# Relative-position attention, multiplied by a routed expert gate, with residual

A Trainium2 kernel in Tile, and a series of changes to it. Each change is traced through the code, then its result is given.

The kernel normalises x, routes each token to one expert by its logits, scatters token rows into `xs_d`, and writes q, k and v to DRAM. An expert loop fills `ys_d`, from which `gate` later gathers rows. `_attention` then walks 128 chunks of 128 queries, four to a unit (32 units), and spreads scoring, band work, value accumulation and `finish` over the steps `k` of the chunk loop. TensorE fills PSUM tiles of the tags `sp`, `mp` and `av`; VectorE and ScalarE drain them, GpSimd masks and gates, and most DMAs go out on `nc.sync`. Tile's dependencies and slot counts order the engines under `tc.manual_schedule()`, and `attention(True)` repeats the pass with full maxima if a softmax sum grew too large.

## The inputs

The reference program's inputs, by name, type and shape:

~~~text
L0_attn_x: float32 [2, 2048, 256]
L0_attn_Wq: float32 [256, 256]
L0_attn_bq: float32 [256]
L0_attn_Wk: float32 [256, 256]
L0_attn_bk: float32 [256]
L0_attn_Wv: float32 [256, 256]
L0_attn_bv: float32 [256]
L0_attn_Wo: float32 [256, 256]
L0_attn_bo: float32 [256]
L0_attn_rel_k: float32 [257, 16]
L0_attn_rel_v: float32 [257, 16]
L0_ffn_W1: float32 [8, 256, 1024]
L0_ffn_W2: float32 [8, 1024, 256]
L0_ffn_Wg: float32 [256, 8]
L0_ffn_bg: float32 [8]
~~~

## The kernel

This version passes the check below.

~~~python
from contextlib import ExitStack
import concourse.bass as bass
import concourse.tile as tile
from concourse import mybir
from concourse._compat import with_exitstack
from concourse.masks import make_identity
F32 = mybir.dt.float32
I32 = mybir.dt.int32
AF = mybir.ActivationFunctionType
ALU = mybir.AluOpType
AX = mybir.AxisListType
PSUM = bass.MemoryType.PSUM
DRAM = bass.MemoryType.DRAM
P = 128
HEADS = 16
HD = 16
HG = 4
NG = HEADS // HG
ONE = 30
RIGHT = 31
SUM = 16
MASS = 17
VW = MASS + 1
LOW = -3.0e38
GREATEST = 1e20
EPS = 1e-5
TB = 512
TE = 256
@with_exitstack
def attn_moe_gate_kernel(
    ctx: ExitStack,
    tc: tile.TileContext,
    x: bass.AP,
    wq: bass.AP,
    wk: bass.AP,
    wv: bass.AP,
    wo: bass.AP,
    bq: bass.AP,
    bk: bass.AP,
    bv: bass.AP,
    bo: bass.AP,
    relk: bass.AP,
    relk_cols: bass.AP,
    ones_rows: bass.AP,
    relv: bass.AP,
    relv_ends: bass.AP,
    relv_cols: bass.AP,
    w1: bass.AP,
    w2: bass.AP,
    wg: bass.AP,
    bg: bass.AP,
    out: bass.AP,
):
    nc = tc.nc
    B, S, D = x.shape
    T = B * S
    E, _, H = w1.shape
    ND, NH, NT = D // P, H // P, T // P
    NC, NQ = S // P, S // TB
    CB = TB // P
    xf = x.flatten_outer_dims()
    of = out.flatten_outer_dims()
    const = ctx.enter_context(tc.tile_pool(name="const", bufs=1))
    dram = ctx.enter_context(tc.tile_pool(name="dram", bufs=1, space=DRAM))
    ident = const.tile([P, P], F32, name="ident")
    make_identity(nc, ident)
    eps_t = const.tile([P, 1], F32, name="eps_t")
    nc.vector.memset(eps_t, EPS)
    wg_t = const.tile([P, ND, E], F32, name="wg_t")
    nc.sync.dma_start(out=wg_t, in_=wg.rearrange("(k p) e -> p k e", p=P))
    bg_t = const.tile([P, E], F32, name="bg_t")
    nc.sync.dma_start(out=bg_t, in_=bg.partition_broadcast(P))
    rank = const.tile([P, E], F32, name="rank")
    for e in range(E):
        nc.vector.memset(rank[:, e : e + 1], float(E - e))
    def load(name, shape, src):
        t = const.tile(shape, F32, name=name)
        nc.gpsimd.dma_start(out=t, in_=src)
        return t
    wq_t = load("wq_t", [P, ND, D], wq.rearrange("(k p) m -> p k m", p=P))
    wk_t = load("wk_t", [P, ND, D], wk.rearrange("(k p) m -> p k m", p=P))
    wv_t = load("wv_t", [P, ND, D], wv.rearrange("(k p) m -> p k m", p=P))
    bq_t = load("bq_t", [P, ND], bq)
    bk_t = load("bk_t", [P, ND], bk)
    bvl = load("bvl", [P, HEADS, HD], bv.partition_broadcast(P))
    rkc = load("rkc", [P, 2], relk_cols)
    rve = load("rve", [P, 2, HD], relv_ends.partition_broadcast(P))
    NE = T // TE + E - 1
    AE = TE // P
    gate_d = dram.tile([P, NT * D], F32, name="gate_d")
    xs_d = dram.tile([NE * TE, D], F32, name="xs_d")
    ys_d = dram.tile([NE * TE, D], F32, name="ys_d")
    q_d = dram.tile([D, T], F32, name="q_d")
    qx_d = dram.tile([2 * HEADS, T], F32, name="qx_d")
    k_d = dram.tile([D, T], F32, name="k_d")
    v_d = dram.tile([B * NG * P, NC * HG * VW], F32, name="v_d")
    slot = const.tile([P, NT], I32, name="slot")
    expert = const.tile([P, NE], I32, name="expert")
    with (
        tc.tile_pool(name="ln", bufs=6) as lnp,
        tc.tile_pool(name="ln1", bufs=1) as ln1,
        tc.tile_pool(name="proj", bufs=2) as prp,
        tc.tile_pool(name="lnps", bufs=3, space=PSUM) as lnps,
        tc.tile_pool(name="lgps", bufs=1, space=PSUM) as lgps,
        tc.tile_pool(name="pps", bufs=4, space=PSUM) as pps,
    ):
        xnT = ln1.tile([P, ND, T], F32, name="xnT")
        xn = ln1.tile([P, NT, D], F32, name="xn")
        plog = lgps.tile([P, NT, E], F32, name="plog")
        for i in range(T // TB):
            xt = lnp.tile([P, CB, D], F32, name="xt")
            nc.sync.dma_start(
                out=xt, in_=xf[i * TB : (i + 1) * TB, :].rearrange("(c p) d -> p c d", p=P)
            )
            st = lnp.tile([P, CB, 6], F32, name="st")
            mv = lnp.tile([P, CB, 2], F32, name="mv")
            for c in range(CB):
                nc.vector.bn_stats(out=st[:, c, :], in_=xt[:, c, :])
                nc.vector.bn_aggr(out=mv[:, c, :], in_=st[:, c, :])
            sd = lnp.tile([P, CB], F32, name="sd")
            nc.scalar.activation(sd, mv[:, :, 1], AF.Sqrt, bias=eps_t)
            rs = lnp.tile([P, CB], F32, name="rs")
            nc.vector.reciprocal(rs, sd)
            for c in range(CB):
                nc.vector.tensor_scalar(
                    xn[:, i * CB + c, :],
                    xt[:, c, :],
                    mv[:, c, 0:1],
                    rs[:, c : c + 1],
                    ALU.subtract,
                    ALU.mult,
                )
            for k in range(ND):
                ps = lnps.tile([P, CB, P], F32, name="tps")
                for c in range(CB):
                    nc.tensor.transpose(ps[:, c, :], xn[:, i * CB + c, k * P : (k + 1) * P], ident)
                nc.scalar.copy(
                    xnT[:, k, i * TB : (i + 1) * TB], ps.rearrange("p c q -> p (c q)")
                )
            for c in range(CB):
                t = i * CB + c
                for k in range(ND):
                    nc.tensor.matmul(
                        plog[:, t, :],
                        lhsT=xnT[:, k, t * P : (t + 1) * P],
                        rhs=wg_t[:, k, :],
                        start=(k == 0),
                        stop=(k == ND - 1),
                    )
        zrow = ln1.tile([P, 2, D], F32, name="zrow")
        nc.gpsimd.memset(zrow, 0.0)
        for i in range(NE * TE // (2 * P)):
            nc.sync.dma_start(
                out=xs_d[i * 2 * P : (i + 1) * 2 * P, :].rearrange("(a p) d -> p a d", p=P), in_=zrow
            )
        lg = ln1.tile([P, NT, E], F32, name="lg")
        nc.vector.tensor_tensor(
            lg, plog, bg_t.unsqueeze(1).to_broadcast([P, NT, E]), ALU.add
        )
        top = ln1.tile([P, NT, 1], F32, name="top")
        nc.vector.tensor_reduce(top, lg, AX.X, ALU.max)
        key = ln1.tile([P, NT, E], F32, name="key")
        nc.vector.tensor_tensor(key, lg, top.to_broadcast([P, NT, E]), ALU.is_equal)
        nc.vector.tensor_tensor(
            key, key, rank.unsqueeze(1).to_broadcast([P, NT, E]), ALU.mult
        )
        top2 = ln1.tile([P, NT, 1], F32, name="top2")
        nc.vector.tensor_reduce(top2, key, AX.X, ALU.max)
        onehot = ln1.tile([P, NT, E], F32, name="onehot")
        nc.vector.tensor_tensor(onehot, key, top2.to_broadcast([P, NT, E]), ALU.is_equal)
        before = ln1.tile([P, P], F32, name="before")
        nc.gpsimd.memset(before, 1.0)
        nc.gpsimd.affine_select(
            out=before, in_=before, compare_op=ALU.is_ge, fill=0.0, base=-1,
            pattern=[[1, P]], channel_multiplier=-1,
        )
        ones = ln1.tile([P, P], F32, name="ones")
        nc.gpsimd.memset(ones, 1.0)
        flat = onehot.rearrange("p t e -> p (t e)")
        pr = lnps.tile([P, NT, E], F32, name="tps")
        nc.tensor.matmul(pr.rearrange("p t e -> p (t e)"), lhsT=before, rhs=flat, start=True, stop=True)
        pt = lnps.tile([P, NT, E], F32, name="tps")
        nc.tensor.matmul(pt.rearrange("p t e -> p (t e)"), lhsT=ones, rhs=flat, start=True, stop=True)
        tot = ln1.tile([P, NT, E], F32, name="tot")
        nc.vector.tensor_copy(tot, pt)
        run = tot
        step = 1
        while step < NT:
            nxt = ln1.tile([P, NT, E], F32, name=f"run{step}")
            nc.vector.tensor_copy(nxt[:, :step, :], run[:, :step, :])
            nc.vector.tensor_tensor(nxt[:, step:, :], run[:, step:, :], run[:, : NT - step, :], ALU.add)
            run, step = nxt, step * 2
        ni = ln1.tile([P, E], I32, name="ni")
        nc.vector.tensor_scalar(ni, run[:, NT - 1, :], float(TE - 1), None, ALU.add)
        bits = TE.bit_length() - 1
        nc.vector.tensor_scalar(ni, ni, bits, bits, ALU.arith_shift_right, ALU.logical_shift_left)
        ends = ln1.tile([P, E], F32, name="ends")
        nc.vector.tensor_copy(ends, ni)
        first = ln1.tile([P, E], F32, name="first")
        nc.vector.memset(first[:, 0:1], 0.0)
        for e in range(1, E):
            nc.vector.tensor_copy(first[:, e : e + 1], ends[:, e - 1 : e])
            nc.vector.tensor_tensor(
                ends[:, e : e + 1], ends[:, e : e + 1], ends[:, e - 1 : e], ALU.add
            )
        at = ln1.tile([P, NT, E], F32, name="at")
        nc.vector.tensor_tensor(at, run, tot, ALU.subtract)
        nc.vector.tensor_tensor(at, pr, at, ALU.add)
        nc.vector.tensor_tensor(at, at, first.unsqueeze(1).to_broadcast([P, NT, E]), ALU.add)
        nc.vector.tensor_tensor(at, at, onehot, ALU.mult)
        slotf = ln1.tile([P, NT, 1], F32, name="slotf")
        nc.vector.tensor_reduce(slotf, at, AX.X, ALU.add)
        nc.vector.tensor_copy(slot, slotf[:, :, 0])
        begin = ln1.tile([P, NE], F32, name="begin")
        nc.gpsimd.iota(
            begin, pattern=[[TE, NE]], base=0, channel_multiplier=0,
            allow_small_or_imprecise_dtypes=True,
        )
        over = ln1.tile([P, NE, E], F32, name="over")
        nc.vector.tensor_tensor(
            over,
            ends.unsqueeze(1).to_broadcast([P, NE, E]),
            begin.unsqueeze(2).to_broadcast([P, NE, E]),
            ALU.is_le,
        )
        expf = ln1.tile([P, NE, 1], F32, name="expf")
        nc.vector.tensor_reduce(expf, over, AX.X, ALU.add)
        nc.vector.tensor_scalar(expert, expf[:, :, 0], float(E - 1), None, ALU.min)
        scattered = []
        for t in range(NT):
            put = nc.gpsimd.indirect_dma_start(
                out=xs_d,
                out_offset=bass.IndirectOffsetOnAxis(ap=slot[:, t : t + 1], axis=0),
                in_=xn[:, t, :],
                in_offset=None,
            ).ins
            if scattered:
                tc.declare_no_dep(put, scattered[-1], reason="slots differ")
            scattered.append(put)
        nc.vector.tensor_scalar(bq_t, bq_t, HD**-0.5, None, ALU.mult)
        nc.vector.tensor_scalar(bk_t, bk_t, rkc[:, 0:1], None, ALU.add)
        nc.vector.tensor_tensor(
            bvl, bvl, rve[:, 0:1, :].to_broadcast([P, HEADS, HD]), ALU.add
        )
        right = ln1.tile([P, HEADS], F32, name="right")
        nc.vector.tensor_tensor(
            right, rkc[:, 1:2].to_broadcast([P, HEADS]), rkc[:, 0:1].to_broadcast([P, HEADS]),
            ALU.subtract,
        )
        rights = []
        for a in range(ND):
            r = ln1.tile([P, HEADS], F32, name=f"right{a}")
            nc.gpsimd.affine_select(
                out=r, in_=right, compare_op=ALU.is_ge, fill=0.0, base=a * P,
                pattern=[[-HD, HEADS]], channel_multiplier=1,
            )
            nc.gpsimd.affine_select(
                out=r, in_=r, compare_op=ALU.is_ge, fill=0.0, base=HD - 1 - a * P,
                pattern=[[HD, HEADS]], channel_multiplier=-1,
            )
            rights.append(r)
        zq = ln1.tile([HEADS, TB], F32, name="zq")
        nc.gpsimd.memset(zq, 0.0)
        qx_heads = qx_d.rearrange("(h two) t -> h two t", two=2)
        vts = []
        for n in range(2):
            vt = ln1.tile([P, CB, HEADS, VW], F32, name=f"vt{n}")
            nc.gpsimd.memset(vt, 1.0)
            vts.append(vt)
        for i in range(T // TB):
            cols = slice(i * TB, (i + 1) * TB)
            def project(w, a, bias, scale, dst, name):
                ps = pps.tile([P, TB], F32, name="pp")
                for k in range(ND):
                    nc.tensor.matmul(
                        ps,
                        lhsT=w[:, k, a * P : (a + 1) * P],
                        rhs=xnT[:, k, cols],
                        start=(k == 0),
                        stop=(k == ND - 1),
                    )
                t = prp.tile([P, TB], F32, name=name)
                nc.scalar.activation(t, ps, AF.Identity, bias=bias[:, a : a + 1], scale=scale)
                nc.sync.dma_start(out=dst[a * P : (a + 1) * P, cols], in_=t)
                return t
            qs = [project(wq_t, a, bq_t, HD**-0.5, q_d, f"q{a}") for a in range(ND)]
            ps = pps.tile([HEADS, TB], F32, name="pp")
            for a in range(ND):
                nc.tensor.matmul(ps, lhsT=rights[a], rhs=qs[a], start=(a == 0), stop=(a == ND - 1))
            rt = prp.tile([HEADS, TB], F32, name="rt")
            nc.scalar.copy(rt, ps)
            nc.sync.dma_start(out=qx_heads[:, 1, cols], in_=rt)
            nc.sync.dma_start(out=qx_heads[:, 0, cols], in_=zq)
            for a in range(ND):
                project(wk_t, a, bk_t, 1.0, k_d, f"k{a}")
            vt = vts[i % 2]
            for half in range(2):
                ps = pps.tile([P, 2, HEADS, HD], F32, name="pp")
                for c in range(2):
                    t0 = i * TB + (2 * half + c) * P
                    for k in range(ND):
                        nc.tensor.matmul(
                            ps[:, c, :, :],
                            lhsT=xnT[:, k, t0 : t0 + P],
                            rhs=wv_t[:, k, :],
                            start=(k == 0),
                            stop=(k == ND - 1),
                        )
                nc.vector.tensor_tensor(
                    vt[:, 2 * half : 2 * half + 2, :, :HD],
                    ps,
                    bvl.unsqueeze(1).to_broadcast([P, 2, HEADS, HD]),
                    ALU.add,
                )
            b, c0 = divmod(i * CB, NC)
            for g in range(NG):
                G = b * NG + g
                nc.sync.dma_start(
                    out=v_d[G * P : (G + 1) * P, c0 * HG * VW : (c0 + CB) * HG * VW].rearrange(
                        "p (c j x) -> p c j x", c=CB, j=HG
                    ),
                    in_=vt[:, :, g * HG : (g + 1) * HG, :],
                )
    wo_t = load("wo_t", [P, NG, D], wo.rearrange("(g p) m -> p g m", p=P))
    bo_t = load("bo_t", [P, D], bo.partition_broadcast(P))
    relk_t = load("relk_t", [P, TB], relk)
    rvd = load("rvd", [P, 2, HD], relv.rearrange("(a p) d -> p a d", p=P))
    rvc = load("rvc", [P, 2], relv_cols)
    ones_r = load("ones_r", [P, 1], ones_rows)
    vdiff = const.tile([P, 1], F32, name="vdiff")
    nc.vector.tensor_tensor(vdiff, rvc[:, 1:2], rvc[:, 0:1], ALU.subtract)
    with (
        tc.tile_pool(name="setup", bufs=1) as sup,
        tc.tile_pool(name="setupps", bufs=2, space=PSUM) as supps,
    ):
        into = sup.tile([P, HG, 32], F32, name="into")
        nc.gpsimd.memset(into, 0.0)
        for j in range(HG):
            nc.vector.tensor_copy(
                into[32 * j : 32 * j + 32, j, MASS : MASS + 1], vdiff[32 * j : 32 * j + 32, :]
            )
        for g in range(NG):
            ps = supps.tile([P, D], F32, name="so")
            nc.tensor.matmul(
                ps, lhsT=into.rearrange("p j i -> p (j i)"), rhs=wo_t[:, g, :], start=True, stop=True
            )
            nc.vector.tensor_tensor(wo_t[:, g, :], ps, wo_t[:, g, :], ALU.add)
    rel0 = const.tile([P, 1], F32, name="rel0")
    nc.vector.tensor_copy(rel0, relk_t[:, 0:1])
    nc.vector.tensor_scalar(relk_t, relk_t, rel0, None, ALU.subtract)
    nc.vector.tensor_tensor(rvd, rvd, rve[:, 0:1, :].to_broadcast([P, 2, HD]), ALU.subtract)
    q_homes, k_homes = [], []
    for n in range(3):
        t = const.tile([P, TB], F32, name=f"q{n}")
        nc.gpsimd.memset(t, 0.0)
        q_homes.append(t)
    for n in range(2):
        t = const.tile([P, S], F32, name=f"kT{n}")
        nc.vector.tensor_copy(t, ones_r.to_broadcast([P, S]))
        k_homes.append(t)
    NCH = B * NG * NC
    NU = NCH // CB
    stat = const.tile([P, NCH, HG, 2], F32, name="stat")
    nc.gpsimd.memset(stat, LOW)
    recs = const.tile([P, NU, CB, HG], F32, name="recs")
    zeros = const.tile([P, HG, P], F32, name="zeros")
    nc.gpsimd.memset(zeros, 0.0)
    mass = const.tile([P, 32], F32, name="mass")
    nc.gpsimd.memset(mass, 0.0)
    nc.gpsimd.memset(mass[:, MASS : MASS + 1], 1.0)
    shifts = []
    for n in range(2 * CB):
        z = const.tile([P, HG, 32], F32, name=f"shift{n}")
        nc.gpsimd.memset(z, 0.0)
        shifts.append(z)
    qr_d = []
    for n in range(3):
        z = dram.tile([P, HG * TB], F32, name=f"qr_d{n}")
        nc.sync.dma_start(out=z.rearrange("p (j r) -> p j r", r=TB)[:, :, :P], in_=zeros)
        qr_d.append(z)
    after = mybir.DependencyInfo(mybir.DependencyClass.Sync, mybir.DependencyReason.DATA)
    with (
        tc.tile_pool(name="wexp", bufs=2) as wep,
        tc.tile_pool(name="hid", bufs=2) as hidp,
        tc.tile_pool(name="xps", bufs=2, space=PSUM) as xps,
        tc.tile_pool(name="hps", bufs=4, space=PSUM) as hps,
        tc.tile_pool(name="yps", bufs=2, space=PSUM) as yps,
    ):
        for i in range(NE):
            e = nc.sync.value_load(expert[0:1, i : i + 1], min_val=0, max_val=E - 1)
            w1_t = wep.tile([P, ND, H], F32, name="w1_t")
            nc.sync.dma_start(
                out=w1_t, in_=w1[bass.ds(e, 1), :, :].rearrange("o (k p) h -> p (o k) h", p=P)
            )
            w2_t = wep.tile([P, NH, D], F32, name="w2_t")
            nc.sync.dma_start(
                out=w2_t, in_=w2[bass.ds(e, 1), :, :].rearrange("o (k p) d -> p (o k) d", p=P)
            )
            rows_i = slice(i * TE, (i + 1) * TE)
            xs = hidp.tile([P, AE, D], F32, name="xs")
            get = nc.scalar.dma_start(
                out=xs, in_=xs_d[rows_i, :].rearrange("(a p) d -> p a d", p=P)
            ).ins
            for put in scattered:
                tc.add_manual_dep(get, put.name, after, reason="xs_d")
            ps = xps.tile([P, ND, TE], F32, name="xp")
            for k in range(ND):
                for a in range(AE):
                    nc.tensor.transpose(
                        ps[:, k, a * P : (a + 1) * P], xs[:, a, k * P : (k + 1) * P], ident
                    )
            xsT = hidp.tile([P, ND, TE], F32, name="xsT")
            nc.vector.tensor_copy(xsT, ps)
            hT = hidp.tile([P, NH, TE], F32, name="hT")
            for h in range(0, NH, 2):
                ps = hps.tile([P, 2, TE], F32, name="hp")
                for n in range(2):
                    for k in range(ND):
                        nc.tensor.matmul(
                            ps[:, n, :],
                            lhsT=w1_t[:, k, (h + n) * P : (h + n + 1) * P],
                            rhs=xsT[:, k, :],
                            start=(k == 0),
                            stop=(k == ND - 1),
                        )
                nc.scalar.activation(hT[:, h : h + 2, :], ps, AF.Gelu_apprx_tanh)
            yp = yps.tile([P, AE, D], F32, name="yp")
            for a in range(AE):
                for h in range(NH):
                    nc.tensor.matmul(
                        yp[:, a, :],
                        lhsT=hT[:, h, a * P : (a + 1) * P],
                        rhs=w2_t[:, h, :],
                        start=(h == 0),
                        stop=(h == NH - 1),
                    )
            ys = hidp.tile([P, AE, D], F32, name="ys")
            nc.vector.tensor_copy(ys, yp)
            nc.scalar.dma_start(out=ys_d[rows_i, :].rearrange("(a p) d -> p a d", p=P), in_=ys)
    def chunk(c):
        return slice(c * P, (c + 1) * P)
    def attention(again):
        with ExitStack() as own:
            _attention(own, again)
    def _attention(own, again):
        accp = own.enter_context(tc.tile_pool(name="sacc", bufs=1))
        gop = own.enter_context(tc.tile_pool(name="gout", bufs=2))
        kvp = own.enter_context(tc.tile_pool(name="kv", bufs=2))
        qrp = own.enter_context(tc.tile_pool(name="qr", bufs=1))
        rp = own.enter_context(tc.tile_pool(name="r", bufs=3))
        bandp = own.enter_context(tc.tile_pool(name="band", bufs=2))
        wrtp = own.enter_context(tc.tile_pool(name="wrt", bufs=1))
        smp = own.enter_context(tc.tile_pool(name="small", bufs=2))
        exps = own.enter_context(tc.tile_pool(name="exps", bufs=18))
        finp = own.enter_context(tc.tile_pool(name="fin", bufs=1))
        outp = own.enter_context(tc.tile_pool(name="outp", bufs=1))
        scr = own.enter_context(tc.tile_pool(name="scr", bufs=3, space=DRAM))
        sps = own.enter_context(tc.tile_pool(name="sps", bufs=5, space=PSUM))
        avps = own.enter_context(tc.tile_pool(name="avps", bufs=1, space=PSUM))
        mps = own.enter_context(tc.tile_pool(name="mps", bufs=2, space=PSUM))
        own.enter_context(tc.manual_schedule())
        groups, units, chunks, accs = {}, {}, {}, {}
        def load_q(U):
            G, u = divmod(U, NQ)
            b, g = divmod(G, NG)
            q = q_homes[U % 3]
            t0 = b * S + u * TB
            for j in range(HG):
                h = g * HG + j
                nc.sync.dma_start(
                    out=q[32 * j : 32 * j + HD, :], in_=q_d[h * HD : (h + 1) * HD, t0 : t0 + TB]
                )
                nc.sync.dma_start(
                    out=q[32 * j + ONE : 32 * j + 32, :], in_=qx_d[2 * h : 2 * h + 2, t0 : t0 + TB]
                )
            units[U] = {"G": G, "c0": u * CB, "q": q}
        def load_kv(G):
            b, g = divmod(G, NG)
            kT = k_homes[G % 2]
            for j in range(HG):
                h = g * HG + j
                nc.sync.dma_start(
                    out=kT[32 * j : 32 * j + HD, :],
                    in_=k_d[h * HD : (h + 1) * HD, b * S : (b + 1) * S],
                )
            v = kvp.tile([P, NC, HG, VW], F32, name="v")
            nc.sync.dma_start(out=v.rearrange("p c j x -> p (c j x)"), in_=v_d[G * P : (G + 1) * P, :])
            groups[G] = {"kT": kT, "v": v}
        gates = {}
        def gate(i, stage):
            if stage == 0:
                yt = gates[i] = gop.tile([P, CB * D], F32, name="yt")
                for c in range(CB):
                    t = i * CB + c
                    nc.gpsimd.indirect_dma_start(
                        out=yt[:, c * D : (c + 1) * D],
                        out_offset=None,
                        in_=ys_d,
                        in_offset=bass.IndirectOffsetOnAxis(ap=slot[:, t : t + 1], axis=0),
                    )
                return
            yt = gates.pop(i)
            gt = gop.tile([P, CB * D], F32, name="gt2")
            nc.scalar.activation(gt, yt, AF.Tanh, scale=0.5)
            nc.gpsimd.tensor_scalar(gt, gt, 0.5, 0.5, ALU.mult, ALU.add)
            nc.gpsimd.tensor_tensor(gt, gt, yt, ALU.mult)
            nc.sync.dma_start(out=gate_d[:, i * CB * D : (i + 1) * CB * D], in_=gt)
        def chunk_of(n):
            if n not in chunks:
                un = units[n // CB]
                c = un["c0"] + n % CB
                lo, hi = max(c - 1, 0), min(c + 2, NC)
                far = [(a, True) for a in range(lo)] + [(a, False) for a in range(hi, NC)]
                chunks[n] = {
                    "un": un, "gr": groups[un["G"]], "c": c, "i": n % CB, "lo": lo, "hi": hi,
                    "f0": lo - c + 1, "f1": hi - c + 1, "far": far,
                }
            return chunks[n]
        def off_band(n):
            ch = chunk_of(n)
            q, kT, i = ch["un"]["q"], ch["gr"]["kT"], ch["i"]
            banks = -(-len(ch["far"]) // CB)
            most = smp.tile([P, HG, CB], F32, name="most")
            for s in range(banks):
                keys = ch["far"][s * CB : (s + 1) * CB]
                for j in range(HG):
                    ps = sps.tile([P, TB], F32, name="sp")
                    to = 0
                    for left in (True, False):
                        these = [a for a, side in keys if side == left]
                        if these:
                            rows, w = RIGHT if left else RIGHT + 1, len(these) * P
                            nc.tensor.matmul(
                                ps[:, to : to + w],
                                lhsT=q[32 * j : 32 * j + rows, chunk(i)],
                                rhs=kT[32 * j : 32 * j + rows, these[0] * P : these[0] * P + w],
                                start=True,
                                stop=True,
                            )
                            to += w
                    nc.vector.tensor_reduce(most[:, j, s : s + 1], ps[:, :to], AX.X, ALU.max)
            nc.vector.tensor_reduce(stat[:, n, :, 1:2], most[:, :, :banks], AX.X, ALU.max)
        def rel_scores(n, j):
            ch = chunk_of(n)
            if "qr" not in ch:
                ch["qr"] = qrp.tile([P, HG, 3 * P], F32, name="qr")
                ch["qrs"] = 0
            ps = sps.tile([P, TB], F32, name="sp")
            nc.tensor.matmul(
                ps[:, : 3 * P],
                lhsT=ch["un"]["q"][32 * j : 32 * j + 32, chunk(ch["i"])],
                rhs=relk_t[32 * j : 32 * j + 32, P:],
                start=True,
                stop=True,
            )
            def drain():
                nc.vector.tensor_copy(ch["qr"][:, j, :], ps[:, : 3 * P])
                ch["qrs"] += 1
                if ch["qrs"] < HG:
                    return
                d = qr_d[n % 3]
                nc.sync.dma_start(
                    out=d.rearrange("p (j r) -> p j r", r=TB)[:, :, P:], in_=ch["qr"]
                )
                ch["r"] = rp.tile([P, HG, 3 * P], F32, name="r")
                nc.sync.dma_start(
                    out=ch["r"],
                    in_=bass.AP(
                        d.tensor, d.offset + P - 1, [[HG * TB - 1, P], [TB, HG], [1, 3 * P]]
                    ),
                )
            return drain
        def band_scores(n, j):
            ch = chunk_of(n)
            f0, f1 = ch["f0"], ch["f1"]
            bw = (f1 - f0) * P
            ps = sps.tile([P, TB], F32, name="sp")
            nc.tensor.matmul(
                ps[:, :bw],
                lhsT=ch["un"]["q"][32 * j : 32 * j + RIGHT, chunk(ch["i"])],
                rhs=ch["gr"]["kT"][32 * j : 32 * j + RIGHT, ch["lo"] * P : ch["lo"] * P + bw],
                start=True,
                stop=True,
            )
            def drain():
                r = ch["r"][:, j, f0 * P : f1 * P]
                nc.vector.tensor_tensor_reduce(
                    out=r,
                    in0=ps[:, :bw],
                    in1=r,
                    scale=1.0,
                    scalar=LOW,
                    op0=ALU.add,
                    op1=ALU.max,
                    accum_out=stat[:, n, j, 0:1],
                )
                ch["raw"] = ch.get("raw", 0) + 1
                if ch["raw"] == HG:
                    nc.vector.tensor_reduce(
                        shifts[n % (2 * CB)][:, :, ONE : ONE + 1], stat[:, n, :, :], AX.X, ALU.max,
                        negate=True,
                    )
            return drain
        def band_weights(n, heads):
            ch = chunk_of(n)
            r, f0, f1 = ch["r"], ch["f0"], ch["f1"]
            for j in heads:
                nc.scalar.activation(
                    r[:, j, f0 * P : f1 * P],
                    r[:, j, f0 * P : f1 * P],
                    AF.Exp,
                    bias=shifts[n % (2 * CB)][:, j, ONE : ONE + 1],
                )
            if j < HG - 1:
                return
            if f0 > 0:
                nc.gpsimd.memset(r[:, :, : f0 * P], 0.0)
            if f1 < 3:
                nc.gpsimd.memset(r[:, :, f1 * P :], 0.0)
            d = scr.tile([P, HG * 3 * P], F32, name="w_d")
            nc.gpsimd.dma_start(out=d, in_=r.rearrange("p j k -> p (j k)"))
            ch["wr"] = bandp.tile([P, HG, 2 * P], F32, name="wr")
            nc.gpsimd.dma_start(
                out=ch["wr"],
                in_=bass.AP(d.tensor, d.offset, [[HG * 3 * P + 1, P], [3 * P, HG], [1, 2 * P]]),
            )
        def put_shifts(U):
            ps = mps.tile([P, TB], F32, name="mp")
            for i in range(CB):
                z = shifts[(U * CB + i) % (2 * CB)]
                nc.tensor.transpose(ps[:, chunk(i)], z.rearrange("p j i -> p (j i)"), ident)
            q = units[U]["q"]
            nc.vector.tensor_tensor(q, ps, q, ALU.add)
        def turn_band(n, part):
            ch = chunk_of(n)
            f0, f1 = ch["f0"], ch["f1"]
            nf = f1 - f0
            if part >= nf:
                return
            if part == 0:
                ch["wt"] = bandp.tile([P, HG * 3, P], F32, name="wt")
            ps = mps.tile([P, HG, P], F32, name="mp")
            for x in range(HG):
                j, f = divmod(part * HG + x, nf)
                nc.tensor.transpose(ps[:, x, :], ch["r"][:, j, chunk(f0 + f)], ident)
            dst = ch["wt"][:, part * HG : (part + 1) * HG, :]
            if part == 1:
                nc.scalar.copy(dst, ps)
            else:
                nc.vector.tensor_copy(dst, ps)
            if part == nf - 1 and f1 == 3:
                ch["wm"] = bandp.tile([P, HG, P], F32, name="wm")
                nc.gpsimd.affine_select(
                    out=ch["wm"],
                    in_=ch["wt"][:, : HG * nf, :].rearrange("p (j f) q -> p j f q", f=nf)[:, :, nf - 1, :],
                    compare_op=ALU.is_ge,
                    fill=0.0,
                    base=0,
                    pattern=[[0, HG], [-1, P]],
                    channel_multiplier=1,
                )
        def turn_rel(n, pair):
            ch = chunk_of(n)
            if pair == 0:
                ch["wrt"] = wrtp.tile([P, HG, 2, P], F32, name="wrt")
            ps = mps.tile([P, 2, 2, P], F32, name="mp")
            for jj in range(2):
                for a in range(2):
                    nc.tensor.transpose(ps[:, jj, a, :], ch["wr"][:, 2 * pair + jj, chunk(a)], ident)
            dst = ch["wrt"][:, 2 * pair : 2 * pair + 2, :, :]
            if pair == 0:
                nc.scalar.copy(dst, ps)
            else:
                nc.vector.tensor_copy(dst, ps)
        def band_values(n):
            ch = chunk_of(n)
            un, v, c, f0, f1 = ch["un"], ch["gr"]["v"], ch["c"], ch["f0"], ch["f1"]
            nf = f1 - f0
            if ch["i"] == 0:
                un["band"] = bandp.tile([P, TB], F32, name="band")
            ps = mps.tile([P, P], F32, name="mp")
            def add(lhsT, rhs, start=False, stop=False):
                for j in range(HG):
                    w = lhsT(j)
                    nc.tensor.matmul(
                        ps[32 * j : 32 * j + w.shape[-1], :], lhsT=w, rhs=rhs(j), start=start,
                        stop=stop, skip_group_check=True,
                    )
            wm = ch["wm"] if f1 == 3 else zeros
            add(lambda j: mass, lambda j: wm[:, j, :], start=True)
            for f in range(f0, f1):
                add(
                    lambda j: v[:, c - 1 + f, j, :MASS],
                    lambda j: ch["wt"][:, j * nf + f - f0, :],
                )
            for a in range(2):
                add(lambda j: rvd[:, a, :], lambda j: ch["wrt"][:, j, a, :], stop=(a == 1))
            nc.scalar.copy(un["band"][:, chunk(ch["i"])], ps)
            del chunks[n]
        def far_tiles(U):
            c0 = units[U]["c0"]
            tiles = [[(kc, 0, TB, RIGHT, 0)] for kc in range(0, c0 - 1)]
            tiles += [[(kc, 0, TB, RIGHT + 1, 0)] for kc in range(c0 + CB + 1, NC)]
            for pair in (((-1, 1, CB), (1, 3, CB)), ((0, 2, CB), (3, 0, 2)), ((4, 0, 3), (2, 0, 1))):
                t, at = [], 0
                for dk, a, e in pair:
                    if 0 <= c0 + dk < NC:
                        t.append((c0 + dk, a * P, e * P, RIGHT if e == CB else RIGHT + 1, at))
                        at += (e - a) * P
                if t:
                    tiles.append(t)
            return tiles
        def far_scores(U, tile_, j, exs):
            un = units[U]
            q, kT = un["q"], groups[un["G"]]["kT"]
            n = sum(e - a for _, a, e, _, _ in tile_)
            ps = sps.tile([P, TB], F32, name="sp")
            for kc, a, e, rows, at in tile_:
                nc.tensor.matmul(
                    ps[:, at : at + e - a],
                    lhsT=kT[32 * j : 32 * j + rows, chunk(kc)],
                    rhs=q[32 * j : 32 * j + rows, a:e],
                    start=True,
                    stop=True,
                )
            def drain():
                exs[j] = exps.tile([P, TB], F32, name="ex")
                nc.scalar.activation(exs[j][:, :n], ps[:, :n], AF.Exp)
            return drain
        def far_values(U, piece, exs):
            un = units[U]
            v = groups[un["G"]]["v"]
            kc, a, e, rows, at = piece
            cols = MASS if rows == RIGHT else VW
            for j in range(HG):
                nc.tensor.matmul(
                    un["av"][32 * j : 32 * j + cols, a:e],
                    lhsT=v[:, kc, j, :cols],
                    rhs=exs[j][:, at : at + e - a],
                    start=False,
                    stop=False,
                    skip_group_check=True,
                )
        def open_values(U):
            units[U]["av"] = avps.tile([P, TB], F32, name="av")
            nc.vector.memset(units[U]["av"], 0.0)
        def close_values(U):
            un = units[U]
            un["o"] = finp.tile([P, TB], F32, name="o")
            nc.vector.tensor_tensor(un["o"], un["av"], un["band"], ALU.add)
        def finish(U, stage):
            un = units[U]
            o, c0 = un["o"], un["c0"]
            b, g = divmod(un["G"], NG)
            if stage == 0:
                ps = mps.tile([P, CB, HG, 32], F32, name="mp")
                for i in range(CB):
                    nc.tensor.transpose(
                        ps[:, i, :, :].rearrange("p j i -> p (j i)"), o[:, chunk(i)], ident
                    )
                nc.vector.reciprocal(recs[:, U, :, :], ps[:, :, :, SUM])
                un["rec"] = smp.tile([P, CB, HG, 32], F32, name="recw")
                nc.gpsimd.tensor_copy(
                    un["rec"], recs[:, U, :, :].unsqueeze(3).to_broadcast([P, CB, HG, 32])
                )
                return
            if stage == 1:
                ps = mps.tile([P, TB], F32, name="mp")
                for i in range(CB):
                    nc.tensor.transpose(
                        ps[:, chunk(i)], un["rec"][:, i, :, :].rearrange("p j i -> p (j i)"), ident
                    )
                nc.vector.tensor_tensor(o, ps, o, ALU.mult)
                return
            i = 2 * (stage - 2)
            c = c0 + i
            if g == 0 and c == 0:
                accs[b] = accp.tile([P, NC, D], F32, name="sacc")
            ps = mps.tile([P, 2, D], F32, name="mp")
            for n in range(2):
                nc.tensor.matmul(
                    ps[:, n, :], lhsT=o[:, chunk(i + n)], rhs=wo_t[:, g, :], start=True, stop=True
                )
            sc = accs[b][:, c : c + 2, :]
            if g == 0:
                nc.vector.tensor_tensor(sc, ps, bo_t.unsqueeze(1).to_broadcast([P, 2, D]), ALU.add)
                return
            nc.vector.tensor_tensor(sc, ps, sc, ALU.add)
            if g < NG - 1:
                return
            t0 = b * NC + c
            src = slice(t0 * P, (t0 + 2) * P)
            gt = outp.tile([P, 2, D], F32, name="gt")
            nc.sync.dma_start(
                out=gt.rearrange("p c d -> p (c d)"), in_=gate_d[:, t0 * D : (t0 + 2) * D]
            )
            xt = outp.tile([P, 2, D], F32, name="xo")
            nc.sync.dma_start(out=xt, in_=xf[src, :].rearrange("(c p) d -> p c d", p=P))
            nc.gpsimd.tensor_tensor(gt, gt, sc, ALU.mult)
            nc.gpsimd.tensor_tensor(xt, xt, gt, ALU.add)
            nc.sync.dma_start(out=of[src, :].rearrange("(c p) d -> p c d", p=P), in_=xt)
        if again:
            for n in range(NCH):
                if n % NC == 0:
                    load_kv(n // NC)
                if n % CB == 0:
                    load_q(n // CB)
                off_band(n)
            chunks.clear()
        load_q(0)
        load_kv(0)
        for drain in [rel_scores(0, j) for j in range(HG)]:
            drain()
        values = []
        queues = [[] for _ in range(HG)]
        credit, step = 0, 0
        open_values(0)
        def halves(tile_):
            for kc, a, e, rows, at in tile_:
                w = min(e - a, 2 * P)
                for x in range(0, e - a, w):
                    yield kc, a + x, min(a + x + w, e), rows, at + x
        def give_values(share):
            nonlocal credit
            credit = min(credit + share, 8 * P)
            while values and values[0][3] <= step and 2 * credit >= values[0][1][2] - values[0][1][1]:
                U, piece, exs, _, last = values.pop(0)
                far_values(U, piece, exs)
                credit -= piece[2] - piece[1]
                if last:
                    close_values(U)
                    if U + 1 < NU:
                        open_values(U + 1)
                    if values:
                        values[0][3] = max(values[0][3], step + 1)
        n = 0
        while n < NCH or values or any(queues) or n <= NCH + 2 * CB:
            U, i = divmod(n, CB)
            G, m = divmod(n, NC)
            live = n < NCH
            if i == 0 and 0 < U <= NU:
                tiles = far_tiles(U - 1)
                for t in tiles:
                    exs = {}
                    for j in range(HG):
                        queues[j].append((U - 1, t, exs, step + 2, t is tiles[-1]))
                even = [len(tiles) * (x + 1) // CB - len(tiles) * x // CB for x in range(CB)]
            if not live:
                steps = max(5, max(len(x) for x in queues)) if n >= NCH + CB else 5
            else:
                steps = 2 + (even[i] if U > 0 else 3)
            rel_at, band_at = (0, 0, 1, 2), tuple(steps - 3 + x for x in (0, 1, 2, 2))
            small = {}
            def at(k, what, *args):
                small.setdefault(k, []).append((what, args))
            if i == 0 and 0 < U <= NU:
                at(0, put_shifts, U - 1)
            if live and i == 1 and U + 1 < NU:
                at(2, load_q, U + 1)
            if live and m == 6 and (G + 1) * NC < NCH:
                at(0, load_kv, G + 1)
            if not again:
                if 2 <= n < 2 + T // TB:
                    at(3, gate, n - 2, 0)
                if 4 <= n < 4 + T // TB:
                    at(2, gate, n - 4, 1)
            if 0 <= n - 2 < NCH:
                at(0, turn_rel, n - 2, 0)
                at(0, turn_rel, n - 2, 1)
                at(3, band_values, n - 2)
            if 0 <= n - 1 < NCH:
                for k, heads in ((0, (0,)), (1, (1, 2)), (2, (3,))):
                    at(k, band_weights, n - 1, heads)
                for k, part in ((2, 0), (4, 1), (4, 2)):
                    at(k, turn_band, n - 1, part)
            Uf, stage = divmod(n - 1, CB)
            if 0 <= Uf - 2 < NU:
                at(2 if stage else 4, finish, Uf - 2, stage)
            for k in range(steps):
                drains, filled = [], []
                for j in range(HG):
                    if n + 1 < NCH and k == rel_at[j]:
                        filled.append((1, j, rel_scores, (n + 1, j), None))
                    elif live and k == band_at[j]:
                        filled.append((1, j, band_scores, (n, j), None))
                    elif queues[j] and queues[j][0][3] <= step:
                        Uv, t, exs, _, last = queues[j].pop(0)
                        filled.append((0, j, far_scores, (Uv, t, j, exs), last))
                mine = [x for x in filled if x[0] == 0]
                other = [x for x in filled if x[0] == 1]
                filled = []
                while mine or other:
                    filled += mine[:1] + other[:1]
                    mine, other = mine[1:], other[1:]
                drains = [what(*args) for _, _, what, args, _ in filled]
                for drain in drains:
                    drain()
                for what, args in small.get(k, []):
                    what(*args)
                if not live:
                    give_values(5 * P)
                elif k % 2:
                    give_values((5 if k == 3 else 7) * P)
                step += 1
                for kind, j, _, args, last in filled:
                    if kind == 0 and len(args[3]) == HG and not args[3].get("given"):
                        Uv, t, _, exs = args
                        exs["given"] = True
                        pieces = list(halves(t))
                        for x, piece in enumerate(pieces):
                            values.append([Uv, piece, exs, step, last and x == len(pieces) - 1])
            n += 1
    attention(False)
    with (
        tc.tile_pool(name="flag", bufs=1) as fp,
        tc.tile_pool(name="flagps", bufs=1, space=PSUM) as fps,
    ):
        ok = fp.tile([P, NU * CB * HG], F32, name="ok")
        nc.vector.reciprocal(ok, recs.rearrange("p u c j -> p (u c j)"))
        nc.vector.tensor_scalar(ok, ok, 10.0 * GREATEST, GREATEST, ALU.min, ALU.is_lt)
        least = fp.tile([P, 1], F32, name="least")
        nc.vector.tensor_reduce(least, ok, AX.X, ALU.min)
        every = fp.tile([P, P], F32, name="every")
        nc.gpsimd.memset(every, 1.0)
        ps = fps.tile([P, 1], F32, name="count")
        nc.tensor.matmul(ps, lhsT=every, rhs=least, start=True, stop=True)
        flag = const.tile([P, 1], I32, name="flag")
        nc.vector.tensor_scalar(flag, ps, -1.0, float(P), ALU.mult, ALU.add)
    again = nc.values_load(flag[0:1, 0:1], min_val=0, max_val=P)
    with tc.If(again > 0):
        attention(True)
def _heads(w):
    import numpy as np
    wide = np.zeros((*w.shape[:-1], HEADS, 32), w.dtype)
    wide[..., :HD] = w.reshape(*w.shape[:-1], HEADS, HD)
    return wide
def _layout(i):
    import numpy as np
    a = {k[3:]: np.asarray(v) for k, v in i.items()}
    D = a["attn_x"].shape[-1]
    ones_rows = np.zeros((HG, 32), a["attn_bk"].dtype)
    ones_rows[:, [ONE, RIGHT]] = 1.0
    rk, rv = a["attn_rel_k"], a["attn_rel_v"]
    ext = np.concatenate([np.repeat(rk[:1], P, 0), rk[1:], np.repeat(rk[-1:], P, 0)], 0)
    relk = np.zeros((HG, 32, ext.shape[0]), rk.dtype)
    relk[:, :HD, :] = ext.T
    cols = np.zeros((HG, 32, 2), rv.dtype)
    cols[:, :HD, :] = rv[[0, -1]].T
    return {
        "x": a["attn_x"],
        "wq": a["attn_Wq"].T,
        "wk": a["attn_Wk"].T,
        "wv": a["attn_Wv"].T,
        "wo": _heads(a["attn_Wo"]).reshape(D, HEADS * 32).T,
        "bq": a["attn_bq"].reshape(-1, P).T,
        "bk": a["attn_bk"].reshape(-1, P).T,
        "bv": a["attn_bv"].reshape(HEADS, HD),
        "bo": a["attn_bo"],
        "relk": relk.reshape(P, -1),
        "relk_cols": np.tile(rk[[0, -1]].T, (P // HD, 1)),
        "ones_rows": ones_rows.reshape(P, 1),
        "relv": rv[:-1],
        "relv_ends": rv[[0, -1]],
        "relv_cols": cols.reshape(P, 2),
        "w1": a["ffn_W1"],
        "w2": a["ffn_W2"],
        "wg": a["ffn_Wg"],
        "bg": a["ffn_bg"],
    }
def kernel(**inputs):
    import numpy as np
    import concourse.bacc as bacc
    from concourse.bass_utils import run_bass_kernel_spmd
    nc = bacc.Bacc("TRN2", target_bir_lowering=False, num_devices=1)
    arrays, args = {}, {}
    for name, a in _layout(inputs).items():
        a = np.ascontiguousarray(a)
        arrays[f"in_{name}_dram"] = a
        args[name] = nc.dram_tensor(
            f"in_{name}_dram", a.shape, mybir.dt.from_np(a.dtype), kind="ExternalInput"
        ).ap()
    args["out"] = nc.dram_tensor("out_0_dram", args["x"].shape, F32, kind="ExternalOutput").ap()
    with tile.TileContext(nc) as tc:
        attn_moe_gate_kernel(tc, **args)
    r = run_bass_kernel_spmd(nc, [arrays], core_ids=[0])
    return r.results[0]["out_0_dram"]
~~~

## The check

Each version is built for the chip and then run in the instruction-level simulator with its race detector on. The run must end, and the outputs must be finite and agree with the reference within bounds. A version can fail by a data race (a PSUM bank conflict among them), a semaphore race, a deadlock, NaN or inf, wrong values, a read of memory that it has not written, or a refusal by the build. The simulator fills memory that was never written with NaN and refuses most reads of bytes that still belong to an earlier tile. Tile gives a tile its slot at its first write; tiles of one tag take their slots in the order in which the code first writes them, while other ready work may be reordered; a deadlock over slots is found when the kernel is built.

## Change 1, to the kernel above

~~~diff
--- before.py
+++ after.py
@@ -452,7 +452,7 @@
         wrtp = own.enter_context(tc.tile_pool(name="wrt", bufs=1))
         smp = own.enter_context(tc.tile_pool(name="small", bufs=2))
         exps = own.enter_context(tc.tile_pool(name="exps", bufs=18))
-        finp = own.enter_context(tc.tile_pool(name="fin", bufs=1))
+        finp = own.enter_context(tc.tile_pool(name="fin", bufs=2))
         outp = own.enter_context(tc.tile_pool(name="outp", bufs=1))
         scr = own.enter_context(tc.tile_pool(name="scr", bufs=3, space=DRAM))
         sps = own.enter_context(tc.tile_pool(name="sps", bufs=5, space=PSUM))
@@ -864,18 +864,20 @@
                     at(3, gate, n - 2, 0)
                 if 4 <= n < 4 + T // TB:
                     at(2, gate, n - 4, 1)
+            if 0 <= n - 3 < NCH:
+                at(1, band_values, n - 3)
             if 0 <= n - 2 < NCH:
-                at(0, turn_rel, n - 2, 0)
-                at(0, turn_rel, n - 2, 1)
-                at(3, band_values, n - 2)
+                at(0, turn_band, n - 2, 2)
+                at(4, turn_rel, n - 2, 0)
+                at(4, turn_rel, n - 2, 1)
             if 0 <= n - 1 < NCH:
                 for k, heads in ((0, (0,)), (1, (1, 2)), (2, (3,))):
                     at(k, band_weights, n - 1, heads)
-                for k, part in ((2, 0), (4, 1), (4, 2)):
-                    at(k, turn_band, n - 1, part)
-            Uf, stage = divmod(n - 1, CB)
+                for part in range(2):
+                    at(2, turn_band, n - 1, part)
+            Uf, stage = divmod(n - 2, CB)
             if 0 <= Uf - 2 < NU:
-                at(2 if stage else 4, finish, Uf - 2, stage)
+                at(0, finish, Uf - 2, stage)
             for k in range(steps):
                 drains, filled = [], []
                 for j in range(HG):
@@ -900,7 +902,7 @@
                 if not live:
                     give_values(5 * P)
                 elif k % 2:
-                    give_values((5 if k == 3 else 7) * P)
+                    give_values((5 if k == 1 else 7) * P)
                 step += 1
                 for kind, j, _, args, last in filled:
                     if kind == 0 and len(args[3]) == HG and not args[3].get("given"):
~~~

It moves `band_values`, `turn_rel`, the third part of `turn_band` and `finish` to later points of the chunk loop, gives `finp` two buffers and shifts the smaller `give_values` share to `k == 1`. Two things are to be checked: whether each `wt`, `wr`, `wrt`, `wm` and `r` tile is last read before its slot is needed again, and whether the `while` bound reaches every stage of `finish` for the last unit.

In chunk `n`, the `r` of chunk n+1 is loaded after the last `rel_scores` drain at `k` 2, into the slot of chunk n-2, whose last reader `turn_band(n-2, 2)` stands at `k` 0. `wt` of n-1 starts at `k` 2, after `band_values(n-3)` at `k` 1. The slot that `wr` of n-1 takes at `k` 2 was read by `turn_rel` at `k` 4 one chunk earlier. `wrt` restarts at `k` 4, after that `band_values`. `wm` of n-2 follows `band_values(n-4)`, one chunk earlier. `steps` is at least 5, so all these points run and every slot is free in time.

`divmod(n - 2, CB)` yields unit 31, stage 3 at n = 4·33 + 3 + 2 = 137. `n <= NCH + 2 * CB` ends at 136. Unit 31's 14 entries per head are popped one a step from `k` 2 of chunk 128 and are gone in chunk 131, with `5 * P` given per step, so `values` and `queues` do not prolong the loop. `finish(31, 3)` is never called. It has c = 14 and t0 = 30, so flat rows 3840 to 4095 of `out` keep the simulator's NaN fill.

Verdict: it produces NaN or inf.

Result: the version produced NaN or inf.

~~~text
output 0 (2, 2048, 256): relative error nan (under 2e-2 is asked for); farthest at (1, 1792, 0): nan for -0.5894971489906311; 65536 of 1048576 elements are not finite
~~~

## Change 2, to the kernel above

~~~diff
--- before.py
+++ after.py
@@ -362,7 +362,7 @@
     NU = NCH // CB
     stat = const.tile([P, NCH, HG, 2], F32, name="stat")
     nc.gpsimd.memset(stat, LOW)
-    recs = const.tile([P, NU, CB, HG], F32, name="recs")
+    sums = const.tile([P, NU, CB, HG], F32, name="sums")
     zeros = const.tile([P, HG, P], F32, name="zeros")
     nc.gpsimd.memset(zeros, 0.0)
     mass = const.tile([P, 32], F32, name="mass")
@@ -452,8 +452,8 @@
         wrtp = own.enter_context(tc.tile_pool(name="wrt", bufs=1))
         smp = own.enter_context(tc.tile_pool(name="small", bufs=2))
         exps = own.enter_context(tc.tile_pool(name="exps", bufs=18))
-        finp = own.enter_context(tc.tile_pool(name="fin", bufs=1))
-        outp = own.enter_context(tc.tile_pool(name="outp", bufs=1))
+        finp = own.enter_context(tc.tile_pool(name="fin", bufs=2))
+        outp = own.enter_context(tc.tile_pool(name="outp", bufs=2))
         scr = own.enter_context(tc.tile_pool(name="scr", bufs=3, space=DRAM))
         sps = own.enter_context(tc.tile_pool(name="sps", bufs=5, space=PSUM))
         avps = own.enter_context(tc.tile_pool(name="avps", bufs=1, space=PSUM))
@@ -758,11 +758,26 @@
                     nc.tensor.transpose(
                         ps[:, i, :, :].rearrange("p j i -> p (j i)"), o[:, chunk(i)], ident
                     )
-                nc.vector.reciprocal(recs[:, U, :, :], ps[:, :, :, SUM])
+                rec = smp.tile([P, CB, HG], F32, name="rec")
+                nc.vector.reciprocal(rec, ps[:, :, :, SUM])
                 un["rec"] = smp.tile([P, CB, HG, 32], F32, name="recw")
-                nc.gpsimd.tensor_copy(
-                    un["rec"], recs[:, U, :, :].unsqueeze(3).to_broadcast([P, CB, HG, 32])
-                )
+                eng = nc.vector if U == NU - 1 else nc.gpsimd
+                eng.tensor_copy(un["rec"], rec.unsqueeze(3).to_broadcast([P, CB, HG, 32]))
+                nc.vector.tensor_scalar(
+                    sums[:, U, :, :], ps[:, :, :, SUM], 10.0 * GREATEST, None, ALU.min
+                )
+            if g == NG - 1 and stage < 2:
+                t0 = b * NC + c0 + 2 * stage
+                gt = outp.tile([P, 2, D], F32, name="gt")
+                nc.sync.dma_start(
+                    out=gt.rearrange("p c d -> p (c d)"), in_=gate_d[:, t0 * D : (t0 + 2) * D]
+                )
+                xt = outp.tile([P, 2, D], F32, name="xo")
+                nc.sync.dma_start(
+                    out=xt, in_=xf[t0 * P : (t0 + 2) * P, :].rearrange("(c p) d -> p c d", p=P)
+                )
+                un["ends", stage] = gt, xt
+            if stage == 0:
                 return
             if stage == 1:
                 ps = mps.tile([P, TB], F32, name="mp")
@@ -788,16 +803,11 @@
             nc.vector.tensor_tensor(sc, ps, sc, ALU.add)
             if g < NG - 1:
                 return
-            t0 = b * NC + c
-            src = slice(t0 * P, (t0 + 2) * P)
-            gt = outp.tile([P, 2, D], F32, name="gt")
-            nc.sync.dma_start(
-                out=gt.rearrange("p c d -> p (c d)"), in_=gate_d[:, t0 * D : (t0 + 2) * D]
-            )
-            xt = outp.tile([P, 2, D], F32, name="xo")
-            nc.sync.dma_start(out=xt, in_=xf[src, :].rearrange("(c p) d -> p c d", p=P))
-            nc.gpsimd.tensor_tensor(gt, gt, sc, ALU.mult)
-            nc.gpsimd.tensor_tensor(xt, xt, gt, ALU.add)
+            gt, xt = un["ends", stage - 2]
+            eng = nc.vector if U == NU - 1 else nc.gpsimd
+            eng.tensor_tensor(gt, gt, sc, ALU.mult)
+            eng.tensor_tensor(xt, xt, gt, ALU.add)
+            src = slice((b * NC + c) * P, (b * NC + c + 2) * P)
             nc.sync.dma_start(out=of[src, :].rearrange("(c p) d -> p c d", p=P), in_=xt)
         if again:
             for n in range(NCH):
@@ -834,7 +844,7 @@
                     if values:
                         values[0][3] = max(values[0][3], step + 1)
         n = 0
-        while n < NCH or values or any(queues) or n <= NCH + 2 * CB:
+        while n < NCH or values or any(queues) or n <= NCH + 2 * CB + 1:
             U, i = divmod(n, CB)
             G, m = divmod(n, NC)
             live = n < NCH
@@ -864,18 +874,20 @@
                     at(3, gate, n - 2, 0)
                 if 4 <= n < 4 + T // TB:
                     at(2, gate, n - 4, 1)
+            if 0 <= n - 3 < NCH:
+                at(1, band_values, n - 3)
             if 0 <= n - 2 < NCH:
-                at(0, turn_rel, n - 2, 0)
-                at(0, turn_rel, n - 2, 1)
-                at(3, band_values, n - 2)
+                at(0, turn_band, n - 2, 2)
+                at(4, turn_rel, n - 2, 0)
+                at(4, turn_rel, n - 2, 1)
             if 0 <= n - 1 < NCH:
                 for k, heads in ((0, (0,)), (1, (1, 2)), (2, (3,))):
                     at(k, band_weights, n - 1, heads)
-                for k, part in ((2, 0), (4, 1), (4, 2)):
-                    at(k, turn_band, n - 1, part)
-            Uf, stage = divmod(n - 1, CB)
+                for part in range(2):
+                    at(2, turn_band, n - 1, part)
+            Uf, stage = divmod(n - 2, CB)
             if 0 <= Uf - 2 < NU:
-                at(2 if stage else 4, finish, Uf - 2, stage)
+                at(0, finish, Uf - 2, stage)
             for k in range(steps):
                 drains, filled = [], []
                 for j in range(HG):
@@ -915,11 +927,10 @@
         tc.tile_pool(name="flag", bufs=1) as fp,
         tc.tile_pool(name="flagps", bufs=1, space=PSUM) as fps,
     ):
-        ok = fp.tile([P, NU * CB * HG], F32, name="ok")
-        nc.vector.reciprocal(ok, recs.rearrange("p u c j -> p (u c j)"))
-        nc.vector.tensor_scalar(ok, ok, 10.0 * GREATEST, GREATEST, ALU.min, ALU.is_lt)
+        most = fp.tile([P, 1], F32, name="most")
+        nc.vector.tensor_reduce(most, sums.rearrange("p u c j -> p (u c j)"), AX.X, ALU.max)
         least = fp.tile([P, 1], F32, name="least")
-        nc.vector.tensor_reduce(least, ok, AX.X, ALU.min)
+        nc.vector.tensor_scalar(least, most, GREATEST, None, ALU.is_lt)
         every = fp.tile([P, P], F32, name="every")
         nc.gpsimd.memset(every, 1.0)
         ps = fps.tile([P, 1], F32, name="count")
~~~

It delays band work and `finish`, lengthens the loop by one, loads `gt` and `xo` in earlier stages with two `outp` and `finp` buffers, and derives the flag from `sums`. Two things are to be checked: whether each `o`, `gt` and `xo` slot is released before its next tile's first write without a circular wait, and whether `sums` raises the flag in every case that `recs` did.

Up to unit 29, `close_values(U)` runs in chunk 4U+8, `k` 3; units 30 and 31 close in chunks 128 and 131. `finish(U, 3)`, the last reader of `o`, stands in chunk 4U+13, `k` 0. With two slots, unit U+2 claims U's slot in chunk 4U+16; units 30 and 31 claim slots last read in chunks 125 and 129. `gt` and `xo` are loaded in chunks 4U+10 and 4U+11, consumed in 4U+12 and 4U+13, and claimed again from 4U+14. Each first write therefore follows its slot's last reader in the code, and no circle forms. `finish(31, 3)` falls on n = 137, inside the bound.

Stage 0 stores 512 capped sums per partition, the last in chunk 134. Formerly `least` was 0 when any twice-inverted sum, capped at `10.0 * GREATEST`, was not below `GREATEST`; now the largest capped sum takes that comparison once, equal up to rounding. An infinite sum became 0, then infinity, then the cap; now it is capped directly. Row `SUM` adds exponentials times 1.0, so infinities of opposite sign never meet.

Verdict: it passes the check.

Result: the version passed the check.

## Change 3, on top of change 2

~~~diff
--- before.py
+++ after.py
@@ -912,7 +912,7 @@
                 if not live:
                     give_values(5 * P)
                 elif k % 2:
-                    give_values((5 if k == 3 else 7) * P)
+                    give_values((5 if k == 1 else 7) * P)
                 step += 1
                 for kind, j, _, args, last in filled:
                     if kind == 0 and len(args[3]) == HG and not args[3].get("given"):
~~~

It moves the smaller `give_values` share of `5 * P` from step `k == 3` to step `k == 1` of each live chunk. Two things are to be checked: whether the `far_values` calls still release `exps` slots in time for the `ex` tiles that `far_scores` drains write, and whether `close_values` still sets `un["o"]` after `un["band"]` is complete and before stage 0 of `finish` reads it.

A live chunk has five or six steps and gives at odd `k`: 5 + 7 = 12 units of `P`, or 5 + 7 + 7 = 19. Chunk 127 aside, each head scores at most three tiles in the first case and four in the second, at most `4 * P` each, so at most 12 or 16 are asked for. The count of live `ex` tiles peaks at `k` 1, before the give: at most 12 in ordinary chunks. Chunk 127 has no `rel_scores`, so every head scores at `k` 0 and 1 and the count reaches 15. The credit at that `k` 1 is 3 + 5 = 8, which pays for two full tiles and releases eight slots. `exps` has 18, so no `ex` write waits for a `far_values` that comes later in the code.

Up to unit 29, unit U's last tile is scored at `k` 1 of chunk 4U+8 and enters `values` after that step's give. The 7 added at `k` 3 covers it, and `close_values(U)` runs there. `band_values(4U+3)` ran in chunk 4U+6, and stage 0 of `finish` runs in 4U+10. Units 30 and 31 close in chunks 128 and 131, after bands completed in 126 and 130 and before stage 0 in 130 and 134.

Verdict: it passes the check.

Result: the version passed the check.

## Change 4, to the kernel above

~~~diff
--- before.py
+++ after.py
@@ -379,14 +379,16 @@
         nc.sync.dma_start(out=z.rearrange("p (j r) -> p j r", r=TB)[:, :, :P], in_=zeros)
         qr_d.append(z)
     after = mybir.DependencyInfo(mybir.DependencyClass.Sync, mybir.DependencyReason.DATA)
-    with (
-        tc.tile_pool(name="wexp", bufs=2) as wep,
-        tc.tile_pool(name="hid", bufs=2) as hidp,
-        tc.tile_pool(name="xps", bufs=2, space=PSUM) as xps,
-        tc.tile_pool(name="hps", bufs=4, space=PSUM) as hps,
-        tc.tile_pool(name="yps", bufs=2, space=PSUM) as yps,
-    ):
-        for i in range(NE):
+    def work(tiles):
+        with ExitStack() as own:
+            _work(own, tiles)
+    def _work(own, tiles):
+        wep = own.enter_context(tc.tile_pool(name="wexp", bufs=2))
+        hidp = own.enter_context(tc.tile_pool(name="hid", bufs=2))
+        xps = own.enter_context(tc.tile_pool(name="xps", bufs=2, space=PSUM))
+        hps = own.enter_context(tc.tile_pool(name="hps", bufs=4, space=PSUM))
+        yps = own.enter_context(tc.tile_pool(name="yps", bufs=2, space=PSUM))
+        for i in tiles:
             e = nc.sync.value_load(expert[0:1, i : i + 1], min_val=0, max_val=E - 1)
             w1_t = wep.tile([P, ND, H], F32, name="w1_t")
             nc.sync.dma_start(
@@ -834,7 +836,7 @@
                     if values:
                         values[0][3] = max(values[0][3], step + 1)
         n = 0
-        while n < NCH or values or any(queues) or n <= NCH + 2 * CB:
+        while n < NCH or values or any(queues) or n <= NCH + 2 * CB + 1:
             U, i = divmod(n, CB)
             G, m = divmod(n, NC)
             live = n < NCH
@@ -864,18 +866,20 @@
                     at(3, gate, n - 2, 0)
                 if 4 <= n < 4 + T // TB:
                     at(2, gate, n - 4, 1)
+            if 0 <= n - 3 < NCH:
+                at(1, band_values, n - 3)
             if 0 <= n - 2 < NCH:
-                at(0, turn_rel, n - 2, 0)
-                at(0, turn_rel, n - 2, 1)
-                at(3, band_values, n - 2)
+                at(0, turn_band, n - 2, 2)
+                at(4, turn_rel, n - 2, 0)
+                at(4, turn_rel, n - 2, 1)
             if 0 <= n - 1 < NCH:
                 for k, heads in ((0, (0,)), (1, (1, 2)), (2, (3,))):
                     at(k, band_weights, n - 1, heads)
-                for k, part in ((2, 0), (4, 1), (4, 2)):
-                    at(k, turn_band, n - 1, part)
-            Uf, stage = divmod(n - 1, CB)
+                for part in range(2):
+                    at(2, turn_band, n - 1, part)
+            Uf, stage = divmod(n - 2, CB)
             if 0 <= Uf - 2 < NU:
-                at(2 if stage else 4, finish, Uf - 2, stage)
+                at(0, finish, Uf - 2, stage)
             for k in range(steps):
                 drains, filled = [], []
                 for j in range(HG):
~~~

It wraps the expert loop in a function `work(tiles)`, delays band work and `finish` in the chunk loop, and extends that loop by one chunk. Two things are to be checked: whether the single `finp` slot lets `close_values` write `o` without waiting on `finish` work queued behind it, and whether every row of `ys_d` that `gate` gathers has been written by the expert code.

`finp` has one buffer. `divmod(n - 2, CB)` with `at(0, finish, Uf - 2, stage)` puts `finish(0, 3)`, the last reader of unit 0's `o`, at `k` 0 of chunk 13. Unit 1's 13 tiles are all scored by `k` 1 of chunk 12 and the last is given at `k` 3, so `close_values(1)` stands one chunk before that reader and stops VectorE, a strict FIFO queue by the Trainium skill's PSUM page. The next transposes on TensorE are `turn_rel(10, 0)`, drained by ScalarE, then `turn_rel(10, 1)` and `turn_band(11, 2)`, both drained by VectorE behind the stopped add. Those two hold both `mps` slots. `finish(0, 3)` needs an `mp` to start, and unit 0's `o` is released only when its matmuls have run. `o` waits for `finish`, `finish` for `mp`, `mp` for the copies, and the copies for `o`.

The expert loop now stands in `_work`, reached only through `work`, and the body goes from these definitions to `attention(False)` without calling it. `gate` would gather unwritten rows of `ys_d`. That shows only in a run; the slot circle already stops the build.

Verdict: it deadlocks.

Result: the version deadlocked.

~~~text
DeadlockException: Deadlock detected!
Tile o_3206 (needed by I-3207, InstTensorTensor from kernel.py::752) is waiting for a slot of tag 'o' (without tag= or offset=, a tile's tag is its name) of pool 'fin' (bufs=1); all of that tag's slots are held by o_2420.
Tile mp_3262 (needed by I-3263, InstMatmult from kernel.py::783) is waiting for a slot of tag 'mp' (without tag= or offset=, a tile's tag is its name) of pool 'mps' (bufs=2); all of that tag's slots are held by mp_3232, mp_3253.
If the tiles on a line above must be live at the same time, raise bufs= for their tag or give some of them another tag.
  line 987, in kernel: with tile.TileContext(nc) as tc:
~~~
